# A change to a kernel

A Trainium2 kernel in raw Bass. Each change is traced through the code before it is run; then its result is given, and at the end why.

## The inputs

From the reference program:

~~~python
kernel_name = 'mk_gps_d1_gnn_r32_e26d86'
~~~

The reference program's inputs, by name, type and shape:

~~~text
x: float32 [3125, 256]
src: int32 [53125]
dst: int32 [53125]
L0_gnn_W_in: float32 [256, 256]
L0_gnn_b_in: float32 [256]
L0_gnn_W_out: float32 [256, 256]
L0_gnn_b_out: float32 [256]
L0_mix_w_qkv: float32 [256, 768]
L0_mix_b_qkv: float32 [768]
L0_mix_kln_g: float32 [32]
L0_mix_kln_b: float32 [32]
L0_mix_vln_g: float32 [32]
L0_mix_vln_b: float32 [32]
L0_mix_w1: float32 [256, 256]
L0_mix_b1: float32 [256]
L0_mix_w2: float32 [256, 256]
L0_mix_b2: float32 [256]
L0_ffn_Wr: float32 [256, 8]
L0_ffn_br: float32 [8]
L0_ffn_W1: float32 [8, 256, 512]
L0_ffn_b1: float32 [8, 512]
L0_ffn_W2: float32 [8, 512, 256]
L0_ffn_b2: float32 [8, 256]
L0_ffn_gamma: float32 [256]
L0_ffn_beta: float32 [256]
~~~

## The kernel

This version passes the check below. Parts that the changes do not touch are left out, as marked.

~~~python
import numpy as np
import concourse.bass as bass
from concourse import mybir
from contextlib import ExitStack
F32, F16, I32 = mybir.dt.float32, mybir.dt.float16, mybir.dt.int32
U8, F8 = mybir.dt.uint8, mybir.dt.float8e4
ACT, ALU, AX = mybir.ActivationFunctionType, mybir.AluOpType, mybir.AxisListType
N, D, E = 3125, 256, 53125
P = 125
T = N // P
R = 5
ROUNDS = T // R
KC = D // 128
HEADS, HD = 8, 32
STEPS = 6
EPS = 1e-5
NX, FF = 8, 512
FM = FF // 128
CAP = float(-(-(N * 125) // (NX * 100)))
GD = 5
G = N // GD
GT = G // P
GPT = P // GD
W = 128
AL = 8
EC = 416
ECH = EC + W - AL
NS = EC // AL
PAD = 4095
FULLP = (E - ECH) // EC + 1
HALVES = (GPT // 2, GPT - GPT // 2)
BATCHES = [3] * 7 + [4]
NB = len(BATCHES)
SAMPLES = (5, 5, 5, 5, 6)
assert 2 * sum(SAMPLES) == NS
REST = G - 512
N_WEIGHTS = 12
MAGIC = 12582912.0
Y_SCALE = 2.0 ** 11
TINY = 2.0 ** -60
LAG = 3
C_ID, C_MASK, C_IOTA, C_GRP, C_NODE, C_END = np.cumsum([0, 128, 128, 128, G, N]).tolist()
def constants():
    c = np.zeros((128, C_END), np.float32)
    c[:, C_ID:C_MASK] = np.eye(128)
    c[:, C_MASK:C_IOTA] = np.kron(np.eye(4), np.ones((32, 32)))
    c[:, C_IOTA:C_GRP] = np.arange(128)
    c[:, C_GRP:C_NODE] = np.arange(G)
    c[:, C_NODE:C_END] = np.arange(N)
    return c
class Links:
    def __init__(self, eng, sem, base=0):
        self.eng, self.sem, self.base, self.n = eng, sem, base, 0
    def __call__(self, ins):
        self.n += 1
        ins.then_inc(self.sem, 1)
        self.eng.wait_ge(self.sem, self.base + self.n)
def gps_kernel(nc, a, out):
    ctx = ExitStack()
    with ctx:
        def sb(name, shape, dt=F32):
            return ctx.enter_context(nc.sbuf_tensor(name, shape, dt))
        def dram(name, shape, dt=F32):
            return nc.dram_tensor(name, shape, dt, kind="Internal").ap()
        def sem(name):
            return ctx.enter_context(nc.semaphore(name))
# ... lines 67 to 79 left out
        kc = big[0:P, T * D:T * D + 2 * R * D].rearrange("p (r f) -> p r f", r=R)
        kvn = big[0:P, T * D + 2 * R * D:T * D + 2 * R * D + R * 2 * KC * 129].rearrange("p (r b f) -> p r b f", r=R, b=2 * KC)
        w_in = sb("w_in", [128, KC, D])
        w_out = sb("w_out", [128, KC, D])
        wq_t = sb("wq_t", [128, KC, D + 1])
        w_kv = sb("w_kv", [128, KC + 1, 2 * D])
        w1 = sb("w1", [128, KC, D])
        w2 = sb("w2", [128, KC, D])
        wr = sb("wr", [128, KC, NX])
        b_in = sb("b_in", [P, D])
        b_add = sb("b_add", [P, 2, D])
        gam = sb("gam", [P, 2, D])
        lnrow = sb("lnrow", [128, 2, D])
        lncol = sb("lncol", [128, 2])
        b1c = sb("b1c", [128, KC])
        br = sb("br", [1, NX])
        ones = sb("ones", [128, 128])
        ones16 = sb("ones16", [128, 1], F16)
        st = sb("st", [P, T, 6])
        mean, rstd, nmr, lnt = (sb(n, [P, T]) for n in ("mean", "rstd", "nmr", "lnt"))
        lnu = sb("lnu", [P, T])
        deg = sb("deg", [128, T])
        deg_raw = sb("deg_raw", [128, T])
        ysum = sb("ysum", [128, KC, T])
        mv = sb("mv", [P, 2])
        scale2 = sb("scale2", [128, 2])
        coef = sb("coef", [128, STEPS])
        invf = sb("invf", [128, STEPS])
        zeros = sb("zeros", [1, 128])
        wsum = sb("wsum", [128, (KC + 1) * 2 * HEADS])
        kvar = sb("kvar", [P, R * 2 * HEADS])
        hmx = sb("hmx", [P, T + 1])
        small = sb("small", [1, 64])
        small_i = sb("small_i", [1, 16], I32)
        idx_u = sb("idx_u", [1, 8], mybir.dt.uint32)
        g_sb = sb("g_sb", [128, KC, D])
        bias1 = sb("bias1", [128, KC])
        fl = sb("fl", [P, 2])
        REGION = 13460
        region = sb("region", [128, REGION])
        def view(at, words, dt=F32, parts=128):
            assert at + words <= REGION
            v = region[0:parts, at:at + words]
            return v if dt == F32 else v.bitcast(dt)
        eq = view(0, 640, F16)[:, 0:2 * G].rearrange("p (a g) -> p a g", a=2)
        iota_g = view(640, 64 * HALVES[1], F16).rearrange("p (m g) -> p m g", m=128)
        OH = 640 + 64 * HALVES[1]
        oh = [view(OH + h * 128 * HALVES[1], 128 * HALVES[1], F16).rearrange("p (a m g) -> p a m g", a=2, m=128)
              for h in range(2)]
        STAGE = OH + 2 * 128 * HALVES[1]
        stage = view(STAGE, R * T * 32, U8).rearrange("p (r m) -> p r m", r=R)
        TOK = STAGE + R * T * 32
# ... lines 132 to 141 left out
        e_f = view(at + 3 * G, 4 * G).rearrange("p (a g) -> p a g", a=4)
        assert at + 7 * G <= TOK
        oh_l = view(at, GD * 320, F16).rearrange("p (d g) -> p d g", d=GD)[:, :, 0:G]
        local = view(at + GD * 320, 320, F16)[:, 0:G]
        assert at + (GD + 1) * 320 <= STAGE
        xn = view(TOK, R * D, F32, P).rearrange("p (r f) -> p r f", r=R)
        xt = view(TOK + R * D, R * KC * P).rearrange("p (r k m) -> p r k m", r=R, k=KC)
# ... lines 149 to 161 left out
        HID = FM * R * P
# ... lines 163 to 168 left out
        WORDS = 2 * KC * FF // 2
# ... lines 170 to 175 left out
        gelu_out = big[:, o3:o3 + 2 * R * P].rearrange("p (s t) -> p s t", s=2)
        assert o3 + 2 * R * P <= 2 * T * D
        at = OH + 2 * R * D
        b1e = view(at, 2 * FM).rearrange("p (e m) -> p e m", e=2)
# ... lines 180 to 184 left out
        scale_row = view(at + 8, 8)
        scale3 = view(at + 16, 8)
        w2_top = view(at + 24, 2)
        assert at + 26 <= STAGE
        yb = view(OH + R * D, R * D, F32, P).rearrange("p (r f) -> p r f", r=R)
        fin = view(STAGE, R * D, F32, P).rearrange("p (r f) -> p r f", r=R)
        x1b = view(STAGE + R * D, R * D, F32, P).rearrange("p (r f) -> p r f", r=R)
        node_row = big[0:P, 0:N]
        oh_g = big[0:P, N:2 * N]
        sums = big[0:P, 2 * N:2 * N + T * (D + 1)].rearrange("p (t f) -> p t f", t=T)
        EP = E // P
        src_all = view(OH, EP, I32, P)
        dst_all = view(OH + EP, EP, I32, P)
        dst_f = view(OH + 2 * EP, EP, F32, P)
        idx_g = view(OH + 3 * EP, 1, I32, P)
        rdeg = view(OH + 3 * EP + 8, T, F32, P)
        rows = view(OH + 3 * EP + 40, D + 1, F32, P)
        ps = ctx.enter_context(nc.psum_tensor("ps", [128, 8, 512], F32))
        def banks(b, n=1):
            return ps[:, b:b + n, :].rearrange("p b c -> p (b c)")
        names = {}
        def sems(*each):
            for n in each:
                names[n] = sem(n)
        sems("waited", "cst_in", "pad_set", "edges_in", "const_in", "code_ready", "windows_out",
             "weights_in", "silu_done", "h_kept", "batch_out", "tile_done", "or_done", "steps_done",
             "gen_init", "gen_step", "gen_stored", "route_ready", "out_ready", "xt_kept", "y_kept",
             "pool_split", "x1_bias", "token_in", "pool_sum", "xn_ready", "xt_ready", "start_ready",
             "got_in", "scale_kept", "sq_used", "pool_high", "gen_dve", "gen_mm", "gen_idx", "gen_rows",
             "y_ready", "b2_ready", "yb_ready", "x1b_ready", "kvw_in", "gelu_done", "hid_ready",
             "var_ready", "std_ready", "turned", "h_biased", "kc_ready", "sq_ready", "kvar_ready",
             "kstd_ready", "row_done", "row_kept", "high_ready", "low_part", "sum_ready", "high_kept",
             "batch_done", "stage_clear", "deg_ready", "mix_done", "w2_done", "acc_turned", "at_ready",
             "var1_ready", "std1_ready", "y_turned", "norm_ready", "warmed", "exp_in", "exp_out",
             "scale3_ready", "halves_high", "hid_done", "hid_split", "ffn_done", "hid_high", "w2_scaled",
             "var2_ready", "std2_ready", "norm2_ready", "normed", "dve_chain", "ones_set", "wkv_ready",
             "stats", "hmax_ready", "cmp_used", "cmp_ready", "code_turned", "local_ready", "h_done",
             "kv_done", "kvn_ready", "dve_kv", "kv_summed", "below_ready", "rows_turned",
             "scale_products", "scale_ready", "oh_ready", "split_ready", "acc_done", "kvbd_ready",
             "matrix_products", "matrices_ready", "flag_part", "x1_mixed", "flag_sum", "flag_ready",
             "gen_add", "gen_onehot", "gen_batch", "gen_added", "gen_end", "acc_in", "out_done",
             "x1_ready", "dve_last", "y_summed", "y_high", "yt_ready", "route_row", "route_products",
             "scales_turned", "maxima_ready", "halves_low", "r_ready", "dve_out")
        S = names
        slot_out = [sem(f"slot_out{j}") for j in range(R)]
        slot_in = [sem(f"slot_in{j}") for j in range(R)]
        out_in = [sem(f"out_in{j}") for j in range(R)]
        x_in = [sem(f"x_in{r}") for r in range(ROUNDS)]
        w1_in = [sem(f"w1_in{e}") for e in range(2)]
        w2_in = [sem(f"w2_in{e}") for e in range(2)]
        block = ctx.enter_context(nc.Block())
        rounds_view = lambda ap: ap.rearrange("(t p) f -> p t f", p=P)
        x_v, out_v, term_v = rounds_view(a["x"]), rounds_view(out), rounds_view(term_dram)
        def row(ap, parts, n):
            return bass.AP(ap.tensor, 0, [[0, parts], [1, n]])
        def apart(eng):
            eng.sem_inc(S["waited"], 1)
        def after(eng, sem, value):
            if not isinstance(value, int) or value > 0:
                eng.wait_ge(sem, value)
        def some(n):
            return not isinstance(n, int) or n >= 0
        def lies(n):
            return not isinstance(n, int) or n < T
        def back(j):
            return 2 if j == 0 else 1
        @block.sync
        def _(sp):
            for j in range(R):
                sp.sem_inc(slot_out[j], 16)
                sp.sem_inc(out_in[j], 16)
            sp.dma_start(cst[:, :], a["const"][:, 0:C_GRP]).then_inc(S["cst_in"], 16)
            for r in range(ROUNDS):
# ... lines 258 to 271 left out
            for dst, src in ((wq_t[:, :, :], a["w_q_t"].rearrange("(k p) f -> p k f", p=128)),
# ... lines 273 to 280 left out
                             (br[:, :], row(a["br"], 1, NX)),
                             (gam[:, 0, :], row(a["gamma"], P, D)),
                             (gam[:, 1, :], row(a["beta"], P, D))):
                sp.dma_start(dst, src).then_inc(S["weights_in"], 16)
                loads += 1
            assert loads == N_WEIGHTS
            sp.wait_ge(S["silu_done"], 2 + T)
            sp.dma_start(term_v, acc[:, :, :]).then_inc(S["h_kept"], 16)
# ... lines 289 to 293 left out
            def load(k, i, j):
                sp.wait_ge(S["tile_done"], T * k + R * i + j - R + 1)
                apart(sp)
                sp.dma_start(stage[0:P, j, :],
                             counts[bass.ds(R * i + j, 1), :, :].rearrange("o p m -> p (o m)")).then_inc(slot_in[j], 16)
# ... lines 299 to 331 left out
            with sp.Fori(0, ROUNDS) as i:
                for j in range(R):
                    sp.wait_ge(S["out_ready"], R + R * i + j + 1)
                    sp.dma_start(out_v[:, bass.ds(R * i + j, 1), :].rearrange("p o f -> p (o f)"),
                                 fin[:, j, :]).then_inc(out_in[j], 16)
            for j in range(R):
                sp.wait_ge(out_in[j], 16 + 16 * ROUNDS)
            sp.wait_ge(S["h_kept"], 16)
        @block.gpsimd
        def _(pool):
# ... lines 342 to 354 left out
            def token_round(i):
                for j in range(R):
                    n = R * i + j
                    pool.wait_ge(S["xn_ready"], n + 1)
                    pool.wait_ge(S["x1_bias"], n + 1)
                    pool.tensor_tensor(pool_t, xn[:, j, :], b_sum, ALU.add).then_inc(S["pool_sum"], 1)
                    pool.wait_ge(S["pool_sum"], n + 2)
                    xr = x1[:, bass.ds(n, 1), :].rearrange("p o f -> p (o f)")
                    pool.tensor_tensor(xr, xr, pool_t, ALU.add).then_inc(S["x1_bias"], 1)
                    pool.wait_ge(S["xt_ready"], 1 + n + 1)
                    pool.tensor_copy(xt_all[:, :, bass.ds(P * n, P)], xt[:, j, :, :]).then_inc(S["xt_kept"], 1)
# ... lines 366 to 377 left out
            for i in range(ROUNDS):
# ... lines 379 to 384 left out
                pool.wait_ge(S["pool_high"], 2 * i + 2)
                pool.tensor_tensor(u[0][:, t, D:2 * D], pool_t, hi, ALU.subtract).then_inc(S["pool_split"], 1)
            pool.wait_ge(S["steps_done"], 1)
            bad = pool.value_load(small_i[0:1, 0:1], min_val=0, max_val=1)
# ... lines 389 to 409 left out
            with pool.Fori(0, ROUNDS) as i:
                for j in range(R):
                    n = R * i + j
                    pool.wait_ge(S["out_ready"], n + 1)
                    pool.tensor_tensor(yb[:, j, :], acc[:, bass.ds(n, 1), :].rearrange("p o f -> p (o f)"),
                                       b2e[:, 0, :], ALU.add).then_inc(S["yb_ready"], 1)
                    pool.tensor_tensor(x1b[:, j, :], x1[:, bass.ds(n, 1), :].rearrange("p o f -> p (o f)"),
                                       gam[:, 1, :], ALU.add).then_inc(S["x1b_ready"], 1)
        @block.scalar
        def _(act):
# ... lines 420 to 431 left out
            act.wait_ge(S["var_ready"], 1)
            act.activation(lnu[:, 0:R], lnt[:, 0:R], ACT.Sqrt).then_inc(S["std_ready"], 1)
            def keep_turned(i, j):
                n = R * i + j
                act.wait_ge(S["turned"], n + 1)
                act.wait_ge(S["xt_kept"], n + 1)
                act.activation(xt[:, j, :, :], banks(4)[:, 0:256].rearrange("p (k m) -> p k m", k=KC)[:, :, 0:P],
                               ACT.Copy).then_inc(S["xt_ready"], 1)
            def token_round(i, first=False, last=False):
                for j in range(R):
                    n = R * i + j
                    if first and j == ROUNDS - 2:
                        act.wait_ge(S["var_ready"], 2)
                        act.activation(lnu[:, R:T], lnt[:, R:T], ACT.Sqrt).then_inc(S["std_ready"], 1)
                    if j < R - 1:
                        keep_turned(i, j + 1)
# ... lines 448 to 472 left out
            with act.Fori(0, ROUNDS) as i:
                for j in range(R - 1):
                    act.activation(u[0][:, bass.ds(R * i + j, 1), 0:D].rearrange("p o f -> p (o f)"),
                                   acc[:, bass.ds(R * i + j, 1), :].rearrange("p o f -> p (o f)"),
                                   ACT.Copy, scale=scale2[0:P, 0:1]).then_inc(S["high_ready"], 1)
            def low(n, at, j):
                act.wait_ge(S["tile_done"], n + 1)
                act.activation(lo_part[:, j, :], banks(j % 3)[0:P, D:2 * D], ACT.Copy,
                               scale=deg[0:P, bass.ds(at, 1)]).then_inc(S["low_part"], 1)
            def high(n, at, j, to):
                act.wait_ge(S["sum_ready"], 2 + n + 1)
                act.activation(u[to][:, bass.ds(at, 1), 0:D].rearrange("p o f -> p (o f)"),
                               u_sum[:, j, :], ACT.Copy).then_inc(S["high_kept"], 1)
            def keep_counts(n, j, batches):
                for b in batches:
                    g, size = sum(BATCHES[:b]), BATCHES[b]
                    act.wait_ge(S["batch_done"], NB + NB * n + b + 1)
                    apart(act)
                    to = stage[0:P, j, :].bitcast(F8).rearrange("p (c m) -> p c m", c=T)
                    act.activation(to[:, :, GD * g:GD * (g + size)].rearrange("p c (s l) -> p s c l", l=GD),
                                   banks(4 + b % 4)[0:P, 0:size * P].rearrange("p (s c l) -> p s c l", s=size, l=GD),
                                   ACT.Copy, scale=0.125, saturate=False).then_inc(S["batch_out"], 1)
            def count_tile(i, j):
                n = R * i + j
                if some(n - 2):
                    low(n - 2, n - 2, (j - 2) % R)
                act.wait_ge(slot_out[j], 16 * i + 16)
                after(act, S["tile_done"], n - R + 1)
                after(act, S["or_done"], n - R + 1)
                keep_counts(n, j, range(NB // 2))
                if some(n - 2):
                    high(n - 2, n - 2, (j - 2) % R, 1)
                keep_counts(n, j, range(NB // 2, NB))
# ... lines 506 to 515 left out
            with act.Fori(0, ROUNDS) as i:
                for m in range(KC):
# ... lines 518 to 520 left out
                    act.activation(hb[:, m, :], banks(2 * m, 2)[:, 0:R * P], ACT.Gelu,
                                   bias=bias1[:, m:m + 1]).then_inc(S["gelu_done"], 1)
            with act.Fori(0, (STEPS - 2) // 2) as it:
                for par in range(2):
# ... lines 525 to 529 left out
            def last_step(i, j, main):
# ... lines 531 to 537 left out
                if some(n - 2) and lies(n - 2):
                    s = (j - 2) % R
                    act.wait_ge(S["var1_ready"], n - 1)
                    act.activation(lnu[:, s:s + 1], lnt[:, s:s + 1], ACT.Sqrt).then_inc(S["std1_ready"], 1)
                    act.wait_ge(S["y_kept"], n - 1)
                    act.wait_ge(S["y_turned"], n - 1)
                    act.wait_ge(S["norm_ready"], n - 1)
                    act.activation(y_in[:, s, :], x1[:, bass.ds(n - 2, 1), :].rearrange("p o f -> p (o f)"), ACT.Identity,
                                   bias=nmr[:, s:s + 1], scale=rstd[:, s:s + 1]).then_inc(S["y_ready"], 1)
            for j in range(R):
                last_step(0, j, True)
# ... lines 549 to 559 left out
            for e in range(2):
                act.activation(w1_hi[:, e, :, :], w1e[:, e, :, :], ACT.Copy, scale=scale3[:, 0:1]).then_inc(S["halves_high"], 1)
            def expert_round(i, first=False):
                for e in range(2):
                    for m in range(FM):
                        at = FM * e + m
                        n = 2 * FM * i + at
                        act.wait_ge(S["hid_done"], n + 1)
                        act.wait_ge(S["hid_split"], n + 1)
                        act.activation(gelu_out[:, at % 2, :], banks(2 * (at % 2), 2)[:, 0:R * P], ACT.Gelu,
                                       bias=b1e[:, e, m:m + 1], scale=scale3[:, 6:7]).then_inc(S["hid_ready"], 1)
                        act.wait_ge(S["hid_ready"], 2 + n + 1)
                        if at == 0:
                            act.wait_ge(S["ffn_done"], R * i + 1)
                        act.activation(hid_hi[:, e, m, :], gelu_out[:, at % 2, :], ACT.Copy,
                                       scale=scale3[:, 1:2]).then_inc(S["hid_high"], 1)
                        if first and at in (FM, FM + 2):
                            b = (at - FM) // 2
                            act.wait_ge(S["w2_scaled"], b + 1)
                            act.activation(w2_hi[:, b, :, :], w2e[:, b, :, :], ACT.Copy).then_inc(S["halves_high"], 1)
                for j in range(R):
                    n = R * i + j
                    act.wait_ge(S["var2_ready"], n + 1)
                    act.activation(lnu[:, j:j + 1], lnt[:, j:j + 1], ACT.Sqrt).then_inc(S["std2_ready"], 1)
                    act.wait_ge(S["norm2_ready"], n + 1)
                    act.activation(yb[:, j, :], yb[:, j, :], ACT.Identity, bias=nmr[:, j:j + 1],
                                   scale=rstd[:, j:j + 1]).then_inc(S["normed"], 1)
            expert_round(0, True)
            with act.Fori(1, ROUNDS) as i:
                expert_round(i)
        @block.vector
        def _(dve):
            def norm_front(link, s, t, v):
                link(dve.tensor_tensor(v, s[:, :, 1], s[:, :, 4], ALU.subtract))
                link(dve.tensor_tensor(v, v, v, ALU.mult))
                link(dve.tensor_tensor(t, s[:, :, 2], s[:, :, 5], ALU.add))
                link(dve.scalar_tensor_tensor(t, v, D / 4.0, t, ALU.mult, ALU.add))
                return dve.tensor_scalar(t, t, 1.0 / D, EPS, ALU.mult, ALU.add)
            def norm_back(link, s, v, m, r):
                link(dve.reciprocal(r, v))
                link(dve.tensor_tensor(m, s[:, :, 1], s[:, :, 4], ALU.add))
                link(dve.tensor_scalar(m, m, 0.5, None, ALU.mult))
            link = Links(dve, S["dve_chain"])
            dve.memset(ones[:, :], 1.0).then_inc(S["ones_set"], 1)
            dve.memset(ones16[:, :], 1.0).then_inc(S["ones_set"], 1)
            dve.memset(small[:, :], 0.0).then_inc(S["ones_set"], 1)
            dve.memset(zeros[:, :], 0.0).then_inc(S["ones_set"], 1)
            dve.memset(kvn[:, :, :, 128], 1.0).then_inc(S["ones_set"], 1)
            for name, c in (("h_biased", 1), ("kc_ready", 2), ("sq_used", 2), ("x1_mixed", R), ("sum_ready", 2), ("gen_added", 1),
                            ("r_ready", R), ("out_ready", R), ("hid_split", 2)):
                dve.sem_inc(S[name], c)
            dve.wait_ge(S["cst_in"], 16)
# ... lines 612 to 616 left out
            dve.tensor_tensor(wv, wv, wsum[:, :].rearrange("p (g o) -> p g o", o=1).to_broadcast([128, (KC + 1) * 2 * HEADS, HD]),
                              ALU.add).then_inc(S["wkv_ready"], 1)
            def statistics(r):
                dve.wait_ge(x_in[r], 16)
                for j in range(R):
                    dve.bn_stats(st[:, R * r + j, :], x1[:, R * r + j, :]).then_inc(S["stats"], 1)
            def deviations(t0, t1, times):
                dve.wait_ge(S["stats"], t1)
                s = st[:, t0:t1, :]
                norm_front(link, s, lnt[:, t0:t1], lnu[:, t0:t1]).then_inc(S["var_ready"], 1)
                dve.wait_ge(S["std_ready"], times)
                norm_back(link, s, lnu[:, t0:t1], mean[:, t0:t1], rstd[:, t0:t1])
            statistics(0)
            deviations(0, R, 1)
            dve.wait_ge(S["wkv_ready"], 1)
            def normalize(n, j):
                dve.tensor_scalar(xn[:, j, :], x1[:, bass.ds(n, 1), :].rearrange("p o f -> p (o f)"),
                                  mean[:, bass.ds(n, 1)], rstd[:, bass.ds(n, 1)],
                                  ALU.subtract, ALU.mult).then_inc(S["xn_ready"], 1)
            def head_sums(n, j):
                dve.wait_ge(S["sq_ready"], n + 1)
                dve.tensor_reduce(kvar[:, 2 * HEADS * j:2 * HEADS * (j + 1)],
                                  sq[:, j % 2, :].rearrange("p (g l) -> p g l", l=HD), AX.X, ALU.add).then_inc(S["sq_used"], 1)
                dve.wait_ge(S["silu_done"], 2 + n + 1)
                dve.tensor_reduce(hmx[:, bass.ds(n, 1)], acc[:, bass.ds(n, 1), :].rearrange("p o f -> p (o f)"),
                                  AX.X, ALU.max).then_inc(S["hmax_ready"], 1)
            def compare(i, j):
                first = sum(SAMPLES) * (i - 1) + sum(SAMPLES[:j])
                dve.wait_ge(S["cmp_used"], first + 1)
                apart(dve)
                for s in range(SAMPLES[j]):
                    dve.tensor_scalar(cmp[:, s, :], grp16[:, :], gds[:, 1, bass.ds(first + s, 1)], None,
                                      ALU.is_gt).then_inc(S["cmp_ready"], 1)
# ... lines 650 to 674 left out
            def token_round(i, last, samples=False, first=False, decoding=False):
# ... lines 676 to 704 left out
                dve.wait_ge(S["sq_used"], 2 + R * i + R)
                dve.tensor_scalar(kvar[:, :], kvar[:, :], 1.0 / HD, EPS, ALU.mult, ALU.add).then_inc(S["kvar_ready"], 1)
                dve.wait_ge(S["kstd_ready"], i + 1)
                klink(dve.reciprocal(kvar[:, :], kvar[:, :]))
# ... lines 709 to 730 left out
            dve.wait_ge(S["rows_turned"], 1)
            dve.tensor_scalar(start_i[:, :], banks(0)[0:P, 0:GT], 1.0, 0.0, ALU.subtract, ALU.max).then_inc(S["start_ready"], 1)
            token_round(3, False)
            token_round(4, True, decoding=True)
# ... lines 735 to 747 left out
            def one_hots(n):
                for h in range(2):
                    size = HALVES[h]
                    dve.wait_ge(S["batch_done"], NB * n + (NB // 2) * (h + 1))
                    dve.tensor_tensor(
                        oh[h][:, :, :, 0:size],
                        iota_g[:, :, 0:size].rearrange("p (o m) g -> p o m g", o=1).to_broadcast([128, 2, 128, size]),
                        eq[:, :, bass.ds(GPT * n + HALVES[0] * h, size)].rearrange("p a (o g) -> p a o g", o=1)
                        .to_broadcast([128, 2, 128, size]), ALU.is_equal).then_inc(S["oh_ready"], 1)
            dve.wait_ge(S["row_done"], GD + 1)
            one_hots(0)
            with dve.Fori(0, ROUNDS) as i:
                for j in range(R - 1):
                    n = R * i + j
                    dve.wait_ge(S["high_ready"], (R - 1) * i + j + 1)
                    dve.scalar_tensor_tensor(u[0][:, bass.ds(n, 1), D:2 * D].rearrange("p o f -> p (o f)"),
                                             acc[:, bass.ds(n, 1), :].rearrange("p o f -> p (o f)"), scale2[0:P, 0:1],
                                             u[0][:, bass.ds(n, 1), 0:D].rearrange("p o f -> p (o f)"),
                                             ALU.mult, ALU.subtract).then_inc(S["split_ready"], 1)
            def new_term(n, at, j, k, to, guard=False):
                nxt = u[to][:, bass.ds(at, 1), :].rearrange("p o f -> p (o f)")
# ... lines 769 to 778 left out
                dve.wait_ge(S["high_kept"], n + 1)
                dve.tensor_tensor(nxt[:, D:2 * D], u_sum[:, j, :], nxt[:, 0:D], ALU.subtract).then_inc(S["split_ready"], 1)
            def first_step(n, j):
                new_term(n, n, j, 0, 1, guard=True)
            dve.wait_ge(S["rows_turned"], 2)
            link(dve.tensor_scalar(deg_raw[0:P, :], banks(5)[0:P, 0:T], 0.125, None, ALU.mult))
            link(dve.tensor_scalar(deg[0:P, :], deg_raw[0:P, :], 0.125, None, ALU.max))
            dve.reciprocal(deg[0:P, :], deg[0:P, :]).then_inc(S["deg_ready"], 1)
            dve.wait_ge(S["deg_ready"], 1)
            one_hots(1)
# ... lines 789 to 849 left out
            with dve.If(bad == 1):
                dve.wait_ge(S["gen_init"], 64)
                glink = Links(dve, S["gen_add"])
                glink(dve.memset(rows[:, D:D + 1], 1.0))
                glink(dve.tensor_copy(dst_f, dst_all))
                dve.sem_inc(S["gen_dve"], 1)
                with dve.Fori(0, STEPS) as k:
                    glink = Links(dve, S["gen_add"], 2 + 4 * k)
                    glink(dve.memset(sums[:, :, :], 0.0))
                    apart(dve)
                    with dve.Fori(0, EP) as e:
                        n = EP * k + e
# ... lines 862 to 870 left out
                    glink(dve.tensor_scalar(rdeg, sums[:, :, D], 1.0, None, ALU.max))
                    glink(dve.reciprocal(rdeg, rdeg))
                    glink(dve.tensor_tensor(sums[:, :, 0:D], sums[:, :, 0:D],
                                            rdeg.rearrange("p (t o) -> p t o", o=1).to_broadcast([P, T, D]), ALU.mult))
# ... lines 875 to 880 left out
            with dve.Else():
                pass
            def last_step(i, j, main):
                n = R * i + j
                if main:
                    at = (STEPS - 1) * T + n
                    dve.wait_ge(S["low_part"], at + 1)
                    dve.scalar_tensor_tensor(u_sum[:, j, :], banks(j % 3)[0:P, 0:D], deg[0:P, bass.ds(n, 1)],
                                             lo_part[:, j, :], ALU.mult, ALU.add).then_inc(S["sum_ready"], 1)
                    dve.wait_ge(S["sum_ready"], 2 + at + 1)
                    after(dve, S["acc_turned"], n - R + 1)
                    dve.scalar_tensor_tensor(at_in[:, j, :], u_sum[:, j, :], coef[0:P, STEPS - 1:STEPS],
                                             acc[:, bass.ds(n, 1), :].rearrange("p o f -> p (o f)"),
                                             ALU.mult, ALU.add).then_inc(S["acc_in"], 1)
                if some(n - 2) and lies(n - 2):
                    s, m = (j - 2) % R, n - 2
                    dve.wait_ge(S["out_done"], m + 1)
                    xr = x1[:, bass.ds(m, 1), :].rearrange("p o f -> p (o f)")
                    dve.tensor_tensor(xr, xr, banks(6)[0:P, 0:D], ALU.add).then_inc(S["x1_ready"], 1)
                    dve.wait_ge(S["x1_ready"], m + 1)
                    ylink = Links(dve, S["dve_last"], 3 * m)
                    apart(dve)
                    ylink(dve.bn_stats(st[:, s, :], xr))
                    apart(dve)
                    ylink(dve.bn_aggr(mv[:, :], st[:, s, :]))
                    dve.tensor_scalar(lnt[:, s:s + 1], mv[:, 1:2], EPS, None, ALU.add).then_inc(S["var1_ready"], 1)
                    dve.wait_ge(S["std1_ready"], m + 1)
                    ylink(dve.reciprocal(rstd[:, s:s + 1], lnu[:, s:s + 1]))
                    dve.scalar_tensor_tensor(nmr[:, s:s + 1], mv[:, 0:1], -1.0, rstd[:, s:s + 1], ALU.mult, ALU.mult).then_inc(S["norm_ready"], 1)
                if some(n - 3) and lies(n - 3):
                    m = n - 3
                    dve.wait_ge(S["y_turned"], R + m + 1)
                    apart(dve)
                    dve.tensor_reduce(ysum[:, :, bass.ds(m, 1)], banks(7)[:, 0:256].rearrange("p (k m) -> p k m", k=KC)[:, :, 0:P],
                                      AX.X, ALU.add).then_inc(S["y_summed"], 1)
                    yt, at = banks(7)[:, 0:256].rearrange("p (k m) -> p k m", k=KC)[:, :, 0:P], bass.ds(P * m, P)
                    dve.tensor_scalar(y_hi[:, :, at], yt, Y_SCALE, None, ALU.mult).then_inc(S["y_high"], 1)
                    dve.wait_ge(S["y_high"], m + 1)
                    apart(dve)
                    dve.scalar_tensor_tensor(y_lo[:, :, at], yt, Y_SCALE, y_hi[:, :, at],
                                             ALU.mult, ALU.subtract).then_inc(S["yt_ready"], 1)
            for j in range(R):
                last_step(0, j, True)
            with dve.Fori(1, ROUNDS) as i:
                for j in range(R):
                    last_step(i, j, True)
            for j in range(LAG):
                last_step(ROUNDS, j, False)
            dve.wait_ge(S["y_summed"], T)
            link(dve.tensor_reduce(meant[:, :], ysum[:, :, :], AX.X, ALU.add))
            dve.tensor_scalar(meant[:, :], meant[:, :], 1.0 / N, None, ALU.mult).then_inc(S["route_row"], 1)
            dve.wait_ge(S["route_products"], 1)
            prob, low, ex = small[0:1, 8:16], small[0:1, 16:24], small[0:1, 24:32]
            top, rec = small[0:1, 48:56], small[0:1, 40:41]
            def softmax(times):
                link(dve.tensor_reduce(rec, prob, AX.X, ALU.max))
                dve.tensor_scalar(low, prob, rec, None, ALU.subtract).then_inc(S["exp_in"], 1)
                dve.wait_ge(S["exp_out"], times)
                link(dve.tensor_reduce(rec, ex, AX.X, ALU.add))
                link(dve.reciprocal(rec, rec))
                link(dve.tensor_scalar(prob, ex, rec, None, ALU.mult))
            link(dve.tensor_tensor(prob, banks(4)[0:1, 0:NX], br[:, :], ALU.add))
            softmax(1)
            link(dve.tensor_scalar(low, prob, float(N), None, ALU.mult))
            link(dve.reciprocal(low, low))
            link(dve.tensor_scalar(low, low, CAP, 1.0, ALU.mult, ALU.min))
            link(dve.tensor_tensor(prob, prob, low, ALU.mult))
# ... lines 948 to 951 left out
            dve.sem_inc(S["route_ready"], 1)
            dve.tensor_scalar(low, top, top[:, 0:1], None, ALU.subtract).then_inc(S["exp_in"], 1)
            dve.wait_ge(S["exp_out"], 3)
            link(dve.tensor_tensor(rec, ex[:, 0:1], ex[:, 1:2], ALU.add))
            link(dve.reciprocal(rec, rec))
            dve.tensor_scalar(small[0:1, 56:58], ex[:, 0:2], rec, None, ALU.mult).then_inc(S["route_row"], 1)
            dve.wait_ge(S["route_products"], 2)
            link(dve.tensor_copy(topw[:, :], banks(4)[:, 16:18]))
            def scales(at, n, to, times):
                top, inv = scale_row[0:n, 0:1], scale_row[0:n, 1:2]
                dve.wait_ge(S["scales_turned"], 2 * times - 1)
                link(dve.tensor_reduce(top, banks(5)[0:n, 0:128], AX.X, ALU.max))
                link(dve.tensor_scalar(top, top, TINY, None, ALU.max))
                link(dve.tensor_scalar(top.bitcast(I32), top.bitcast(I32), 0x7F800000, None, ALU.bitwise_and))
                link(dve.reciprocal(inv, top))
                link(dve.tensor_scalar(scale_row[0:n, 2:2 + n], ident[0:n, 0:n], inv, 2.0 ** 13, ALU.mult, ALU.mult))
                dve.tensor_scalar(scale_row[0:n, 2 + n:2 + 2 * n], ident[0:n, 0:n], top, 2.0 ** -13,
                                  ALU.mult, ALU.mult).then_inc(S["maxima_ready"], 1)
                dve.wait_ge(S["scales_turned"], 2 * times)
                link(dve.tensor_copy(scale3[:, to:to + 2 * n], banks(5)[:, 128:128 + 2 * n]))
            for e in range(2):
                dve.wait_ge(w1_in[e], 32)
# ... lines 974 to 978 left out
            scales(0, 2, 0, 1)
            dve.tensor_scalar(scale3[:, 6:7], scale3[:, 2:3], 1.0 / Y_SCALE, None, ALU.mult).then_inc(S["scale3_ready"], 1)
            for e in range(2):
                dve.wait_ge(S["halves_high"], e + 1)
                dve.scalar_tensor_tensor(w1_lo[:, e, :, :], w1e[:, e, :, :], scale3[:, 0:1], w1_hi[:, e, :, :],
                                         ALU.mult, ALU.subtract).then_inc(S["halves_low"], 1)
            for e in range(2):
                dve.wait_ge(w2_in[e], 32)
                link(dve.tensor_reduce(biggest[:, 6 + e:7 + e], w2e[:, e, :, :], AX.XY, ALU.max, apply_absolute_value=True))
            dve.tensor_tensor(biggest[:, 2:3], biggest[:, 6:7], biggest[:, 7:8], ALU.max).then_inc(S["maxima_ready"], 1)
            def split_hidden(i, at):
                n = 2 * FM * i + at
                e, m = at // FM, at % FM
                dve.wait_ge(S["hid_high"], n + 1)
                apart(dve)
                dve.scalar_tensor_tensor(hid_lo[:, e, m, :], gelu_out[:, at % 2, :], scale3[:, 1:2], hid_hi[:, e, m, :],
                                         ALU.mult, ALU.subtract).then_inc(S["hid_split"], 1)
            split_hidden(0, 0)
            scales(2, 1, 4, 2)
            split_hidden(0, 1)
            link(dve.tensor_tensor(scale3[:, 7:8], scale3[:, 3:4], scale3[:, 5:6], ALU.mult))
            link(dve.tensor_scalar(w2_top, topw, scale3[:, 4:5], None, ALU.mult))
            dve.wait_ge(S["halves_low"], 2)
            for e in range(2):
                dve.tensor_scalar(w2e[:, e, :, :], w2e[:, e, :, :], w2_top[:, e:e + 1], None, ALU.mult).then_inc(S["w2_scaled"], 1)
                split_hidden(0, 2 + 2 * e)
                split_hidden(0, 3 + 2 * e)
            for e in range(2):
                dve.wait_ge(S["halves_high"], 2 + e + 1)
                dve.tensor_tensor(w2_lo[:, e, :, :], w2e[:, e, :, :], w2_hi[:, e, :, :], ALU.subtract).then_inc(S["halves_low"], 1)
                split_hidden(0, 6 + e)
            link(dve.tensor_scalar(b2e[:, 0, :], b2e[:, 0, :], topw[0:P, 0:1], None, ALU.mult))
            dve.scalar_tensor_tensor(b2e[:, 0, :], b2e[:, 1, :], topw[0:P, 1:2], b2e[:, 0, :], ALU.mult, ALU.add).then_inc(S["b2_ready"], 1)
            def result_round(i):
                for j in range(R):
                    n = R * i + j
                    dve.wait_ge(S["ffn_done"], 1 + n + 1)
                    dve.wait_ge(S["yb_ready"], n + 1)
                    dve.scalar_tensor_tensor(yb[:, j, :], banks(4 + j % 4)[0:P, 0:D], scale3[0:P, 7:8], yb[:, j, :],
                                             ALU.mult, ALU.add).then_inc(S["r_ready"], 1)
                    dve.wait_ge(S["r_ready"], R + n + 1)
                    olink = Links(dve, S["dve_out"], 4 * n)
                    olink(dve.bn_stats(st[:, j, :], yb[:, j, :]))
                    apart(dve)
                    olink(dve.bn_aggr(mv[:, :], st[:, j, :]))
                    dve.tensor_scalar(lnt[:, j:j + 1], mv[:, 1:2], EPS, None, ALU.add).then_inc(S["var2_ready"], 1)
                    dve.wait_ge(S["std2_ready"], n + 1)
                    olink(dve.reciprocal(rstd[:, j:j + 1], lnu[:, j:j + 1]))
                    dve.scalar_tensor_tensor(nmr[:, j:j + 1], mv[:, 0:1], -1.0, rstd[:, j:j + 1], ALU.mult, ALU.mult).then_inc(S["norm2_ready"], 1)
                    dve.wait_ge(S["normed"], n + 1)
                    dve.wait_ge(out_in[j], 16 * i + 16)
                    olink(dve.tensor_tensor(fin[:, j, :], yb[:, j, :], gam[:, 0, :], ALU.mult))
                    dve.wait_ge(S["x1b_ready"], n + 1)
                    dve.tensor_tensor(fin[:, j, :], fin[:, j, :], x1b[:, j, :], ALU.add).then_inc(S["out_ready"], 1)
                    assert olink.n == 4
            result_round(0)
            with dve.Fori(1, ROUNDS) as i:
                for at in range(2 * FM):
                    split_hidden(i, at)
                result_round(i)
        @block.tensor
        def _(pe):
            mm = pe.matmul
            def clear(b, n):
                for at in range(0, n, 128):
                    m = min(128, n - at)
                    mm(banks(b)[:, at:at + m], zeros[0:1, :], zeros[0:1, 0:m], start=True, stop=True)
            def add(out, lhs, rhs):
                return mm(out, lhs, rhs, start=False, stop=False, skip_group_check=True)
            def turn(to, src):
                for c in range(KC):
                    ins = pe.transpose(to[:, 128 * c:128 * c + P], src[:, 128 * c:128 * c + 128], ident[0:P, 0:P])
                return ins
            for name, c in (("cmp_used", 1), ("batch_done", NB), ("w2_done", 1), ("y_turned", R), ("gen_mm", 1), ("ffn_done", 1)):
                pe.sem_inc(S[name], c)
            pe.wait_ge(S["cst_in"], 16)
            pe.wait_ge(S["ones_set"], 5)
            clear(1, KC * 129)
            clear(2, KC * 129)
            clear(0, 512)
            clear(3, G - 512)
            def turn_token(i, j):
                n = R * i + j
                pe.wait_ge(S["xn_ready"], n + 1)
                pe.wait_ge(S["xt_ready"], n + 1)
                turn(banks(4), xn[:, j, :]).then_inc(S["turned"], 1)
# ... lines 1065 to 1086 left out
            def head_products(i):
                for j in range(R):
                    pe.wait_ge(S["kvn_ready"], R * i + j + 1)
                    for c in range(KC):
                        add(banks(1)[:, 129 * c:129 * c + 129], kvn[:, j, c, 0:128], kvn[:, j, KC + c, :])
                    add(banks(2)[:, 0:KC * 129], ones[0:P, :],
                        kvn[:, j, KC:2 * KC, :].rearrange("p b f -> p (b f)")).then_inc(S["kv_summed"], 1)
            turn_token(0, 0)
            pe.wait_ge(S["token_in"], 16 * 4)
            pe.wait_ge(S["wkv_ready"], 1)
            token_round(0)
            with pe.Fori(1, 3) as i:
# ... lines 1099 to 1108 left out
            for t in range(GT):
                at = 128 * (t % 4)
                pe.transpose(banks(3 if t < 4 else 0)[:, at:at + P], got[:, t, :], ident[0:P, 0:P]).then_inc(S["code_turned"], 1)
            token_round(4, last=True)
            pe.wait_ge(S["local_ready"], GD)
# ... lines 1114 to 1133 left out
            def products(n):
                for b, size in enumerate(BATCHES):
                    h = 2 * b // NB
                    if b % (NB // 2) == 0:
                        pe.wait_ge(S["oh_ready"], 2 * n + h + 1)
                    pe.wait_ge(S["batch_out"], NB * n + b + 1)
                    g = sum(BATCHES[:b]) - HALVES[0] * h
                    for s in range(size):
                        ins = mm(banks(4 + b % 4)[:, P * s:P * s + P], oh[h][:, 1, :, g + s], oh[h][:, 0, 0:P, g + s],
                                 start=True, stop=True)
                    ins.then_inc(S["batch_done"], 1)
# ... lines 1145 to 1186 left out
            def wide(b, lhs, i, c, k):
                for at, n in ((0, 512), (512, R * P - 512)):
                    ins = mm(banks(b, 2)[:, at:at + n], lhs, xt_all[:, c, bass.ds(R * P * i + at, n)],
                             start=(c == 0), stop=(c == k - 1))
                return ins
            def tile_bank(sem, i, j):
                last = 1 if j == 0 else 4 if j == 4 else 5
                pe.wait_ge(sem, R + R * i + j - last + 1)
# ... lines 1195 to 1209 left out
            def diffuse(k, loads, i, j, src):
                n = T * k + R * i + j
                pe.wait_ge(slot_in[j], 16 * (loads + i + 1))
                pe.wait_ge(S["sum_ready"], n + 1)
                for c in range(T):
                    if j == 0 and c in (0, T - 2, T - 1):
                        pe.wait_ge(S["split_ready"], T * k - ROUNDS + (T - 2 if c == 0 else c + 1))
                    if c in (0, T - 2, T - 1):
                        apart(pe)
                    ins = mm(banks(j % 3)[:, :], stage[0:P, j, 128 * c:128 * c + 128].bitcast(F8), u[src][:, c, :],
                             start=(c == 0), stop=(c == T - 1))
                ins.then_inc(S["tile_done"], 1)
# ... lines 1222 to 1277 left out
            def spread_scales(at, n, times):
                pe.wait_ge(S["maxima_ready"], 2 * times - 1)
                pe.transpose(banks(5)[0:n, 0:128], biggest[:, at:at + n], ident).then_inc(S["scales_turned"], 1)
                pe.wait_ge(S["maxima_ready"], 2 * times)
                mm(banks(5)[:, 128:128 + 2 * n], ones[0:n, :], scale_row[0:n, 2:2 + 2 * n],
                   start=True, stop=True).then_inc(S["scales_turned"], 1)
# ... lines 1284 to 1286 left out
            def expert_round(i, first=False):
                for e in range(2):
                    if first:
                        pe.wait_ge(S["halves_low"], e + 1)
                    for m in range(FM):
                        at = FM * e + m
                        pe.wait_ge(S["hid_ready"], 2 * FM * i + at + 1)
                        b, to = 2 * (at % 2), slice(128 * m, 128 * m + 128)
                        terms = [(w[:, e, c, to], y[:, c, :]) for c in range(KC) for w, y in ((w1_hi, y_hi), (w1_hi, y_lo), (w1_lo, y_hi))]
                        for lhs, y in terms:
                            for col, size in ((0, 512), (512, R * P - 512)):
                                ins = mm(banks(b, 2)[:, col:col + size], lhs, y[:, bass.ds(R * P * i + col, size)],
                                         start=(lhs is terms[0][0]), stop=(lhs is terms[-1][0]))
                        ins.then_inc(S["hid_done"], 1)
                        if first and at == 1:
                            spread_scales(2, 1, 2)
                for j in range(R):
                    tile_bank(S["r_ready"], i, j)
                    for e in range(2):
                        if first and j == 0:
                            pe.wait_ge(S["halves_low"], 2 + e + 1)
                        for m in range(FM):
                            if j == 0:
                                pe.wait_ge(S["hid_split"], 2 + 2 * FM * i + FM * e + m + 1)
                            to = slice(P * j, P * j + P)
                            for k, (h, w) in enumerate(((hid_hi, w2_hi), (hid_hi, w2_lo), (hid_lo, w2_hi))):
                                ins = mm(banks(4 + j % 4)[0:P, 0:D], h[:, e, m, to], w[:, e, m, :],
                                         start=(e == 0 and m == 0 and k == 0), stop=(e == 1 and m == FM - 1 and k == 2))
                    ins.then_inc(S["ffn_done"], 1)
            expert_round(0, True)
            with pe.Fori(1, ROUNDS) as i:
                expert_round(i)
def kernel(**inputs):
# ... lines 1320 to 1324 left out
    bias = x[m + "b_qkv"].reshape(HEADS, 3, HD)
    laid = {
# ... lines 1327 to 1332 left out
        "kln": np.stack([np.tile(x[m + "kln_g"], 4), np.tile(x[m + "kln_b"], 4)], axis=1),
        "vln_g": np.tile(x[m + "vln_g"], HEADS), "vln_b": np.tile(x[m + "vln_b"], HEADS),
# ... lines 1335 to 1343 left out
    for name, v in laid.items():
        arrays["in_" + name] = np.ascontiguousarray(v)
        a[name] = nc.dram_tensor("in_" + name, v.shape, mybir.dt.from_np(v.dtype), kind="ExternalInput").ap()
    out = nc.dram_tensor("out_0", (N, D), F32, kind="ExternalOutput").ap()
# ... lines 1348 to 1350 left out
~~~

## The check

Each version is built for the chip and then run in the instruction-level simulator with its race detector on. The run must end, and the outputs must be finite and agree with the reference within bounds. A version can fail by a data race, a semaphore race, a deadlock, NaN or inf, wrong values, a read of memory that it has not written, or a refusal by the build. The simulator fills memory that was never written with NaN and refuses most reads of bytes that still belong to an earlier tile.

## Change 1, to the kernel above

~~~diff
--- before.py
+++ after.py
@@ -101,7 +101,7 @@
         deg = sb("deg", [128, T])
         deg_raw = sb("deg_raw", [128, T])
         ysum = sb("ysum", [128, KC, T])
-        mv = sb("mv", [P, 2])
+        mv = sb("mv", [P, R, 2])
         scale2 = sb("scale2", [128, 2])
         coef = sb("coef", [128, STEPS])
         invf = sb("invf", [128, STEPS])
@@ -217,7 +217,7 @@
              "batch_done", "stage_clear", "deg_ready", "mix_done", "w2_done", "acc_turned", "at_ready",
              "var1_ready", "std1_ready", "y_turned", "norm_ready", "warmed", "exp_in", "exp_out",
              "scale3_ready", "halves_high", "hid_done", "hid_split", "ffn_done", "hid_high", "w2_scaled",
-             "var2_ready", "std2_ready", "norm2_ready", "normed", "dve_chain", "ones_set", "wkv_ready",
+             "var2_ready", "std2_ready", "dve_chain", "ones_set", "wkv_ready",
              "stats", "hmax_ready", "cmp_used", "cmp_ready", "code_turned", "local_ready", "h_done",
              "kv_done", "kvn_ready", "dve_kv", "kv_summed", "below_ready", "rows_turned",
              "scale_products", "scale_ready", "oh_ready", "split_ready", "acc_done", "kvbd_ready",
@@ -581,9 +581,6 @@
                     n = R * i + j
                     act.wait_ge(S["var2_ready"], n + 1)
                     act.activation(lnu[:, j:j + 1], lnt[:, j:j + 1], ACT.Sqrt).then_inc(S["std2_ready"], 1)
-                    act.wait_ge(S["norm2_ready"], n + 1)
-                    act.activation(yb[:, j, :], yb[:, j, :], ACT.Identity, bias=nmr[:, j:j + 1],
-                                   scale=rstd[:, j:j + 1]).then_inc(S["normed"], 1)
             expert_round(0, True)
             with act.Fori(1, ROUNDS) as i:
                 expert_round(i)
@@ -902,11 +899,11 @@
                     apart(dve)
                     ylink(dve.bn_stats(st[:, s, :], xr))
                     apart(dve)
-                    ylink(dve.bn_aggr(mv[:, :], st[:, s, :]))
-                    dve.tensor_scalar(lnt[:, s:s + 1], mv[:, 1:2], EPS, None, ALU.add).then_inc(S["var1_ready"], 1)
+                    ylink(dve.bn_aggr(mv[:, s, :], st[:, s, :]))
+                    dve.tensor_scalar(lnt[:, s:s + 1], mv[:, s, 1:2], EPS, None, ALU.add).then_inc(S["var1_ready"], 1)
                     dve.wait_ge(S["std1_ready"], m + 1)
                     ylink(dve.reciprocal(rstd[:, s:s + 1], lnu[:, s:s + 1]))
-                    dve.scalar_tensor_tensor(nmr[:, s:s + 1], mv[:, 0:1], -1.0, rstd[:, s:s + 1], ALU.mult, ALU.mult).then_inc(S["norm_ready"], 1)
+                    dve.scalar_tensor_tensor(nmr[:, s:s + 1], mv[:, s, 0:1], -1.0, rstd[:, s:s + 1], ALU.mult, ALU.mult).then_inc(S["norm_ready"], 1)
                 if some(n - 3) and lies(n - 3):
                     m = n - 3
                     dve.wait_ge(S["y_turned"], R + m + 1)
@@ -1009,28 +1006,34 @@
                 split_hidden(0, 6 + e)
             link(dve.tensor_scalar(b2e[:, 0, :], b2e[:, 0, :], topw[0:P, 0:1], None, ALU.mult))
             dve.scalar_tensor_tensor(b2e[:, 0, :], b2e[:, 1, :], topw[0:P, 1:2], b2e[:, 0, :], ALU.mult, ALU.add).then_inc(S["b2_ready"], 1)
+            def result_sum(i, j):
+                n = R * i + j
+                dve.wait_ge(S["ffn_done"], 1 + n + 1)
+                dve.wait_ge(S["yb_ready"], n + 1)
+                dve.scalar_tensor_tensor(yb[:, j, :], banks(4 + j % 4)[0:P, 0:D], scale3[0:P, 7:8], yb[:, j, :],
+                                         ALU.mult, ALU.add).then_inc(S["r_ready"], 1)
+                dve.wait_ge(S["r_ready"], R + n + 1)
+                olink = Links(dve, S["dve_out"], 4 * n - 2 * (j > 0))
+                olink(dve.bn_stats(st[:, j, :], yb[:, j, :]))
+                apart(dve)
+                olink(dve.bn_aggr(mv[:, j, :], st[:, j, :]))
+                dve.tensor_scalar(lnt[:, j:j + 1], mv[:, j, 1:2], EPS, None, ALU.add).then_inc(S["var2_ready"], 1)
+            def result_norm(i, j):
+                n = R * i + j
+                dve.wait_ge(S["std2_ready"], n + 1)
+                olink = Links(dve, S["dve_out"], 4 * n + (4 if j < R - 1 else 2))
+                olink(dve.reciprocal(rstd[:, j:j + 1], lnu[:, j:j + 1]))
+                dve.wait_ge(out_in[j], 16 * i + 16)
+                dve.wait_ge(S["x1b_ready"], n + 1)
+                olink(dve.scalar_tensor_tensor(fin[:, j, :], yb[:, j, :], mv[:, j, 0:1], gam[:, 0, :], ALU.subtract, ALU.mult))
+                dve.scalar_tensor_tensor(fin[:, j, :], fin[:, j, :], rstd[:, j:j + 1], x1b[:, j, :],
+                                         ALU.mult, ALU.add).then_inc(S["out_ready"], 1)
             def result_round(i):
                 for j in range(R):
-                    n = R * i + j
-                    dve.wait_ge(S["ffn_done"], 1 + n + 1)
-                    dve.wait_ge(S["yb_ready"], n + 1)
-                    dve.scalar_tensor_tensor(yb[:, j, :], banks(4 + j % 4)[0:P, 0:D], scale3[0:P, 7:8], yb[:, j, :],
-                                             ALU.mult, ALU.add).then_inc(S["r_ready"], 1)
-                    dve.wait_ge(S["r_ready"], R + n + 1)
-                    olink = Links(dve, S["dve_out"], 4 * n)
-                    olink(dve.bn_stats(st[:, j, :], yb[:, j, :]))
-                    apart(dve)
-                    olink(dve.bn_aggr(mv[:, :], st[:, j, :]))
-                    dve.tensor_scalar(lnt[:, j:j + 1], mv[:, 1:2], EPS, None, ALU.add).then_inc(S["var2_ready"], 1)
-                    dve.wait_ge(S["std2_ready"], n + 1)
-                    olink(dve.reciprocal(rstd[:, j:j + 1], lnu[:, j:j + 1]))
-                    dve.scalar_tensor_tensor(nmr[:, j:j + 1], mv[:, 0:1], -1.0, rstd[:, j:j + 1], ALU.mult, ALU.mult).then_inc(S["norm2_ready"], 1)
-                    dve.wait_ge(S["normed"], n + 1)
-                    dve.wait_ge(out_in[j], 16 * i + 16)
-                    olink(dve.tensor_tensor(fin[:, j, :], yb[:, j, :], gam[:, 0, :], ALU.mult))
-                    dve.wait_ge(S["x1b_ready"], n + 1)
-                    dve.tensor_tensor(fin[:, j, :], fin[:, j, :], x1b[:, j, :], ALU.add).then_inc(S["out_ready"], 1)
-                    assert olink.n == 4
+                    result_sum(i, j)
+                    if j:
+                        result_norm(i, j - 1)
+                result_norm(i, R - 1)
             result_round(0)
             with dve.Fori(1, ROUNDS) as i:
                 for at in range(2 * FM):
~~~

### Trace

1. The hunks, in order.
 - `mv` grows from `[P, 2]` to `[P, R, 2]`, that is from 8 to 40 bytes a partition.
 - The names "norm2_ready" and "normed" leave the semaphore list.
 - Scalar `expert_round` loses its wait on `norm2_ready` and its Identity activation on `yb[:, j, :]`.
 - `last_step` addresses `mv[:, s, :]`, `mv[:, s, 1:2]` and `mv[:, s, 0:1]`.
 - `result_round` is split into `result_sum` and `result_norm`, with norm j-1 after sum j. It touches `yb`, `fin`, `x1b`, `st`, `mv`, `lnt`, `lnu`, `rstd`, PSUM banks 4 to 7, and the semaphores ffn_done, yb_ready, r_ready, dve_out, var2_ready, std2_ready, out_in, x1b_ready and out_ready.

2. Shapes and space. `mv[:, j, :]` is `[125, 2]`, and `mv[:, j, 0:1]` is `[125, 1]`. The fp32 pairs start at byte offsets 0, 8, 16, 24 and 32, all multiples of 4. Growth is 32 bytes a partition, and the total cannot be formed from the printed lines. The `bn_aggr` output keeps the shape it had.

3. Removed names. The printed waits and increments of `norm2_ready` and `normed` were the ACT wait and increment and the DVE increment and wait. All four are removed, so no printed line looks up a missing key. Parts of `last_step`, `token_round` and `kernel` are left out and are not guessed at.

4. Do the `dve_out` bases match the new order? The order in a round is sum0, sum1, norm0, sum2, norm1, sum3, norm2, sum4, norm3, norm4. Each sum links twice (`bn_stats`, `bn_aggr`), and each norm links twice (`reciprocal`, first `fin` write).
 - Round 0, real counts before each block: sum0 0, sum1 2, norm0 4, sum2 6, norm1 8, sum3 10, norm2 12, sum4 14, norm3 16, norm4 18, end 20.
 - `4 * n - 2 * (j > 0)` gives 0, 2, 6, 10, 14 for the sums.
 - `4 * n + (4 if j < R - 1 else 2)` gives 4, 8, 12, 16, 18 for the norms.
 - Round 2 has n = 10..14: sum0 40, norm4 4·14+2 = 58, end 60. Round 4 starts at 80 and ends at 100.
 Every link waits for exactly its own increment, all increments come from one engine, and nothing else in the printed code counts `dve_out`. The count closes.

5. Can `var2_ready` or `std2_ready` be met by the wrong increment? DVE now increments `var2_ready` for tile n+1 possibly before ACT has waited for tile n. ACT waits `n + 1` for tile n, and DVE's increments are attached to its `tensor_scalar` instructions. The Trainium skill's PSUM page states that ScalarE and VectorE queues are strict FIFO. The count n+1 is therefore reached at tile n's instruction, and each count has one meaning. ACT increments `std2_ready` once per tile in order, and `result_norm` waits `n + 1`. At n = 0: var2 reaches 1, ACT writes `lnu[:, 0:1]`, std2 reaches 1, and the reciprocal reads it. At n = 24 the values are 25 on both.

6. Deadlock? sum1 now precedes norm0, so sum1 must not need norm0.
 - sum1 waits `ffn_done >= 3` (initial 1, plus tiles 0 and 1). PE for tile 1 waits `r_ready >= R + 0 + 1 - 5 + 1 = 2`, and r_ready starts at 5.
 - Tile 4 shares bank 4 with tile 0; PE waits `5 + 4 - 4 + 1 = 6`, which sum0 supplies.
 - sum1 waits `yb_ready >= 2`; Pool for n = 1 waits `out_ready >= 2`, initial 5.
 - Round 1, sum1 (n = 6): Pool waits `out_ready >= 7`, which is tiles 0 and 1 of round 0, done before `result_round(1)`. For n = 9 it needs 10, which is norm4 of round 0.
 - norm0 waits std2 of tile 0; ACT needs only var2 of tile 0, already issued. In round 1, ACT reaches its Sqrt loop after the gelus, whose `hid_split` waits are served by the `split_hidden` calls ahead of `result_round(i)`.
 - norm waits `out_in[j] >= 16 * i + 16`: 16 at the start, then 32 after the DMA of tile j of round 0.
 Each wait points to earlier work, so no cycle appears.

7. `yb` hazards. `result_sum` writes `yb[:, j, :]` after `yb_ready`, then waits `r_ready >= R + n + 1` before `bn_stats` reads it. With n = 0 that is 6, initial 5 plus this increment. Its later reader is the first `fin` instruction, after that wait. Pool rewrites `yb[:, j, :]` for tile n+R only at `out_ready >= n + R + 1`, raised by tile n's last instruction, which follows the link on the `yb` reader. ACT no longer touches `yb`.

8. Same-engine hazards, given the VectorE page's warning that a read after write on DVE is not safe without a semaphore.
 - `mv[:, j, :]`: written by `bn_aggr`, linked, then read by the `lnt` instruction and by the first `fin` instruction.
 - `rstd[:, j:j + 1]`: the reciprocal is linked before the final instruction reads it.
 - `fin[:, j, :]`: the first write is linked before the second instruction reads it.
 - `x1b` and `gam`: `x1b_ready` is waited before both; `gam` was loaded with the weights and read at the same place before.

9. Overwrites across rounds. Does anything overwrite `rstd[:, j]` while the final instruction still reads it? That instruction is not linked; it raises `out_ready`. The next reciprocal into slot j is in tile n+R, whose sum waited `yb_ready`, which Pool raised after `out_ready >= n + R + 1`. The chain orders it. `fin[:, j]` is guarded by `out_in[j]`, which follows `out_ready`. `x1b[:, j]` is guarded by Pool's wait. `mv[:, j]` and `st[:, j]` have linked last readers, except the `lnt` read, which is covered by the `std2_ready` wait. `lnt[:, j]` is rewritten after that wait too. `lnu[:, j]` is rewritten by ACT after var2 of tile n+R, raised after the linked reciprocal of tile n.

10. `last_step` with separate slots. Tile m = 0 uses s = 0 (n = 2, j = 2); m = 24 uses n = 26, j = 1, s = 4. `bn_aggr` into `mv[:, s, :]` is linked before its readers, so nothing unwritten is read. The unlinked `nmr` reader raises `norm_ready`; ACT waits for it, then raises `y_ready`. The old code reused the single `mv` on the next tile, whereas now the rewrite is five tiles away. The later DVE wait on `y_turned >= R + m + 1` also stands between; the PE lines linking `y_ready` to it are left out.

11. PSUM. sum j reads bank `4 + j % 4` after `ffn_done`. PE's rewrite waits on `r_ready`: tile 4 on tile 0's, and the next round's tile 0 on `R + R*i`, all five earlier sums. Moving the norms later does not move `r_ready`. No new access touches a bank.

12. Operands and values. Both new `scalar_tensor_tensor` instructions have SBUF tensors starting at partition 0 with a `[125, 1]` fp32 pointer scalar, the kind of operand the VectorE page allows. No quadrants differ. The result is (yb − mean)·gamma·rstd + (x1 + beta), the same layer norm as yb·rstd − mean·rstd, times gamma, plus `x1b`. Only fp32 rounding changes. `rstd` is the reciprocal of the Sqrt of var + EPS, as before.

13. Weighing. The riskiest new access is the final instruction's unlinked read of `rstd[:, j:j + 1]` with tile n+R's reciprocal after it. It is closed by Pool's `pool.wait_ge(S["out_ready"], n + 1)` feeding `yb_ready`. The recounted `dve_out` bases are the other likely place for a slip, and they agree at every block. No fault was found, so the forecast is a pass, with a little doubt left for lines left out.

Verdict before the run: it passes the check (chance of passing: 92 in 100).

### Result

The version passed the check.

## Why change 1 passed

A near version deadlocked:

~~~text
DeadlockException: Deadlock detected!
simulate(): machine quiescent with 33 timeline(s) still parked — deadlock:
  core 0 I-2163: parked on SemWait { wait: SyncWait { sync_type: semaphore, id: 178, ant_name: Some("var2_ready"), wait_mode: sem_ge_imm, wait_value: Some(2), wait_reg: None }, receive_overhead_ns: 8 }
  core 0 I-4850: parked on SemWait { wait: SyncWait { sync_type: semaphore, id: 226, ant_name: Some("dve_out"), wait_mode: sem_ge_imm, wait_value: Some(4), wait_reg: None }, receive_overhead_ns: 11 }
[cut]
~~~

From that version to this one:

~~~diff
--- before.py
+++ after.py
@@ -1014,5 +1014,5 @@
                                          ALU.mult, ALU.add).then_inc(S["r_ready"], 1)
                 dve.wait_ge(S["r_ready"], R + n + 1)
-                olink = Links(dve, S["dve_out"], 4 * n - (j > 0))
+                olink = Links(dve, S["dve_out"], 4 * n - 2 * (j > 0))
                 olink(dve.bn_stats(st[:, j, :], yb[:, j, :]))
                 apart(dve)
@@ -1022,5 +1022,5 @@
                 n = R * i + j
                 dve.wait_ge(S["std2_ready"], n + 1)
-                olink = Links(dve, S["dve_out"], 4 * n + (3 if j < R - 1 else 2))
+                olink = Links(dve, S["dve_out"], 4 * n + (4 if j < R - 1 else 2))
                 olink(dve.reciprocal(rstd[:, j:j + 1], lnu[:, j:j + 1]))
                 dve.wait_ge(out_in[j], 16 * i + 16)
~~~

The riskiest place is the count behind each `Links` base. `Links` waits for `self.base + self.n` on `dve_out`, so the base must equal the increments issued before it. The code sets this rule.

With `result_sum(i, j)` ahead of `result_norm(i, j - 1)`, and two links in every block, sum0 starts at 0, sum1 at 2, norm0 at 4 and sum2 at 6. `4 * n - 2 * (j > 0)` gives 0, 2, 6; `4 * n + (4 if j < R - 1 else 2)` gives 4 for norm0 and 18 for norm4. Each round adds 20.

The near version's `4 * n - (j > 0)` gives sum1 a base of 3. Its `bn_stats` raises the count from 2 to 3, then DVE waits for 4, as the message shows: `dve_out`, `wait_value: Some(4)`. Nothing else raises it. Tile 1's `tensor_scalar` therefore never raises `var2_ready` to 2, and ACT parks on `var2_ready` at 2.

The other altered line fails differently. With base 3, norm0's `reciprocal` link waits for 4, a count already reached before it, so that link orders nothing (not run). The added 4 makes it wait for 5, its own increment.

On a chip. No chip run of this version is shown, and a pass in the simulator leaves that open.

The trace in hindsight. Step 4 decided it: it recounted the `dve_out` bases block by block, and the near run fails on that very count. Recounting the other numbers gives the same values: `r_ready` 2 and 6 in step 6, `out_ready` 7 and 10, and s = 4 at n = 26 in step 10. Step 10's remark on `y_turned` touches PE lines left out, and says so; step 8's `gam` rests on a wait that is not printed, and on the earlier use at that place. The pass settles, for the simulator, the doubts over those unseen lines and over the deadlock question in step 6.

To carry over. When blocks that share one running semaphore count are reordered, write out the real count before each block for a whole round and compare it with every base formula: a base too high hangs, and one too low makes the wait empty.
